# Turning the A·bias0 column into a row on every partition: DRAM round trip replaced by a TensorE product into PSUM

A Trainium2 kernel in raw Bass, reviewed for correctness before it was run.

## The reference

~~~python
import numpy as np
import jax
import jax.numpy as jnp
def _softmax(x, axis=-1):
    return jax.nn.softmax(x, axis=axis)
def _gelu(x):
    return jax.nn.gelu(x, approximate=True)
def _silu(x):
    return jax.nn.silu(x)
def _sigmoid(x):
    return jax.nn.sigmoid(x)
def _layernorm(x, axis=-1, eps=1e-05):
    m = jnp.mean(x, axis=axis, keepdims=True)
    v = jnp.var(x, axis=axis, keepdims=True)
    return (x - m) / jnp.sqrt(v + eps)
def _scatter_add(tgt, idx, src, axis=0):
    return tgt.at[idx].add(src)
def _segment_sum(src, seg, n):
    return jax.ops.segment_sum(src, seg, n)
kernel_name = 'mk_cond_resid_d2_seqx_r4_ebd33e'
def setup_inputs(seed: int=0):
    np.random.seed(seed)
    _w = jnp.asarray
    def _rec_inputs():
        import jax
        import jax.numpy as jnp
        _rk = jax.random.key(seed)
        x = 7.22e-05 + 1 * jax.random.normal(jax.random.fold_in(_rk, 1), (8, 512, 256), jnp.float32)
        _lenS = 512 - jax.random.randint(jax.random.fold_in(_rk, 7), (8,), 0, max(1, 512 // 4) + 1, jnp.int32)
        _lenS2 = 512 - jax.random.randint(jax.random.fold_in(_rk, 8), (8,), 0, max(1, 512 // 4) + 1, jnp.int32)
        cond_8 = jax.random.uniform(jax.random.fold_in(_rk, 11), (8, 8), jnp.float32, 0.0, 0.999837)
        return (x, cond_8)
    x, cond_8 = _rec_inputs()
    def _L0_cond_setup():
        import jax, jax.numpy as jnp
        import numpy as np
        key = jax.random.key(seed)
        k1, k2, k3, k4, k5 = jax.random.split(key, 5)
        B, N, T, O, G = (32, 64, 256, 256, 8)
        x = jax.random.normal(k1, (B, N, T), dtype=jnp.float32)
        y = jax.random.uniform(k2, (B, G), dtype=jnp.float32)
        weight = jax.random.normal(k3, (G, O, T), dtype=jnp.float32) * (1.0 / np.sqrt(T))
        mask = jax.random.uniform(k4, (O, T), dtype=jnp.float32)
        bias = jax.random.normal(k5, (O,), dtype=jnp.float32)
        return {'x': x, 'y': y, 'weight': weight, 'mask': mask, 'bias': bias}
    _L0_cond_all = _L0_cond_setup()
    _L0_cond_in = {k: v for k, v in _L0_cond_all.items() if k in ('weight', 'mask', 'bias')}
    del _L0_cond_all
    def _L1_cond_setup():
        import jax, jax.numpy as jnp
        import numpy as np
        R = 16
        ALPHA = 32.0
        SCALING = ALPHA / R
        key = jax.random.key(seed)
        ks = jax.random.split(key, 6)
        B, T, C, O, E = (16, 375, 256, 256, 8)
        x = jax.random.normal(ks[0], (B, T, C), dtype=jnp.float32)
        w = jax.random.uniform(ks[1], (B, E), dtype=jnp.float32)
        W_base = jax.random.normal(ks[2], (O, C), dtype=jnp.float32) * 0.02
        b_base = jax.random.normal(ks[3], (O,), dtype=jnp.float32) * 0.02
        As = jax.random.normal(ks[4], (E, R, C), dtype=jnp.float32) * 0.02
        Bs = jax.random.normal(ks[5], (E, O, R), dtype=jnp.float32) * 0.02
        return {'x': x, 'w': w, 'W_base': W_base, 'b_base': b_base, 'As': As, 'Bs': Bs}
    _L1_cond_all = _L1_cond_setup()
    _L1_cond_in = {k: v for k, v in _L1_cond_all.items() if k in ('W_base', 'b_base', 'As', 'Bs')}
    del _L1_cond_all
    return {'x': x, 'cond_8': cond_8, 'L0_cond_weight': _L0_cond_in['weight'], 'L0_cond_mask': _L0_cond_in['mask'], 'L0_cond_bias': _L0_cond_in['bias'], 'L1_cond_W_base': _L1_cond_in['W_base'], 'L1_cond_b_base': _L1_cond_in['b_base'], 'L1_cond_As': _L1_cond_in['As'], 'L1_cond_Bs': _L1_cond_in['Bs']}
def reference(x, cond_8, L0_cond_weight, L0_cond_mask, L0_cond_bias, L1_cond_W_base, L1_cond_b_base, L1_cond_As, L1_cond_Bs):
    import jax
    import jax.numpy as jnp
    def _L0_cond_ref(x, y, weight, mask, bias):
        import jax, jax.numpy as jnp
        import numpy as np
        masked_w = weight * mask[None, :, :]
        w_bot = jnp.einsum('bg,got->bot', y, masked_w)
        return jnp.einsum('bnt,bot->bno', x, w_bot) + bias
    def _L1_cond_ref(x, w, W_base, b_base, As, Bs):
        import jax, jax.numpy as jnp
        import numpy as np
        R = 16
        ALPHA = 32.0
        SCALING = ALPHA / R
        out = jnp.einsum('btc,oc->bto', x, W_base) + b_base
        h = jnp.einsum('btc,erc->bter', x, As)
        lora = jnp.einsum('bter,eor,be->bto', h, Bs, w)
        return out + lora * SCALING
    x = x + _L0_cond_ref(x, cond_8, L0_cond_weight, L0_cond_mask, L0_cond_bias)
    x = x + _L1_cond_ref(x, cond_8, L1_cond_W_base, L1_cond_b_base, L1_cond_As, L1_cond_Bs)
    return x
_drawn_inputs = setup_inputs
def setup_inputs(seed=0):
    import zlib
    import numpy as np
    out = dict(_drawn_inputs(seed))
    spreads = {}
    factors = {'L1_cond_b_base': 5.545}
    for name, (base, spread) in spreads.items():
        noise = np.random.default_rng([zlib.crc32(name.encode()), seed]).standard_normal(out[name].shape)
        drawn = base * np.exp(spread * noise) if base else spread * noise
        out[name] = jnp.asarray(drawn.astype(out[name].dtype))
    for name, factor in factors.items():
        out[name] = (out[name] * factor).astype(out[name].dtype)
    return out
~~~

## The kernel before

This version passed the check below.

~~~python
import concourse.bass as bass
from concourse import mybir
from contextlib import ExitStack
def conditional_residual_kernel(nc: bass.Bass, head: bass.AP, rest: bass.AP, packs: bass.AP, factors_A: bass.AP,
                                factors_B: bass.AP,
                                base: bass.AP, rows: bass.AP, xT: bass.AP, outT: bass.AP):
    f32 = mybir.dt.float32
    f32r = mybir.dt.float32r
    bf16 = mybir.dt.bfloat16
    ALU = mybir.AluOpType
    ACT = mybir.ActivationFunctionType
    P = 128
    NB, _, XW = xT.shape
    NT = 2
    TOK = XW // NT
    C = base.shape[1] // NT
    H = P
    NG = 8
    TB = P // NG
    KQ = 2
    TQ = KQ * TB
    NQ = C // TQ
    MIXW = P
    EXPW = KQ * C
    PACKW = EXPW + NT * TQ
    SCALING = 32.0 / 16
    SINGLE = 4
    XBUF = 4
    W1BUF = 4
    WARM = 28
    assert packs.shape == (NQ - 1, P, PACKW)
    column = nc.dram_tensor("A_bias0_dram", (P,), f32, kind="Internal").ap()
    OB0, OB1, OA, OBT = NB, NB + NT, NB + 2 * NT, NB + 2 * NT + C
    OBR = (NT + 1) * C
    OCR = OBR + NT * P
    ROWS = OCR + NB * NG
    cut = MIXW + C
    with ExitStack() as ctx:
        def sb(name, shape, dt=f32):
            return ctx.enter_context(nc.sbuf_tensor(name, shape, dt))
        def pb(name, shape):
            return ctx.enter_context(nc.psum_tensor(name, shape, f32))
        def sem(name):
            return ctx.enter_context(nc.semaphore(name))
        packs_sb = sb("packs_sb", [P, MIXW + NQ * PACKW])
        mix = packs_sb[:, 0:MIXW]
        def pack(q):
            at = MIXW + q * PACKW
            return (packs_sb[:, at:at + EXPW].rearrange("p (k c) -> p k c", k=KQ),
                    packs_sb[:, at + EXPW:at + PACKW].rearrange("p (j t) -> p j t", j=NT))
        lora_sb = sb("lora_sb", [P, OBT + C])
        cond_er = lora_sb[:, 0:NB]
        bias0 = lora_sb[:, OB0:OB0 + NT]
        bias1 = lora_sb[:, OB1:OB1 + NT]
        A_er = lora_sb[:, OA:OA + C]
        B_er = lora_sb[:, OBT:OBT + C]
        base_sb = sb("base_sb", [P, NT, C])
        rows_sb = sb("rows_sb", [P, ROWS])
        base_rows = rows_sb[:, 0:NT * C].rearrange("p (j c) -> p j c", j=NT)
        bias0_row = rows_sb[:, NT * C:OBR]
        B_rows = rows_sb[:, OBR:OCR].rearrange("p (j r) -> p j r", j=NT)
        cond_row = rows_sb[:, OCR:ROWS].rearrange("p (b g) -> p b g", b=NB)
        x_sb = sb("x_sb", [P, NB, NT, TOK])
        warm = sb("warm", [P, 128], bf16)
        table_sb = sb("table_sb", [P, 1])
        ident = sb("ident", [P, P])
        row_products = sb("row_products", [P, C])
        A_bias0 = sb("A_bias0", [P, 1])
        bias_sum = sb("bias_sum", [P, NT])
        base_bias0 = sb("base_bias0", [P, NT])
        A_bias0_row = sb("A_bias0_row", [P, P])
        B_products = sb("B_products", [P, NT, P])
        expert_bias = sb("expert_bias", [P, NT, NG])
        cond_products = sb("cond_products", [P, NT, NB, NG])
        low_bias = sb("low_bias", [P, NT, NB])
        bias_sb = sb("bias_sb", [P, NT, NB])
        A_hi = sb("A_hi", [P, C], f32r)
        A_lo = sb("A_lo", [P, C], f32r)
        B_hi = sb("B_hi", [P, NB, C], f32r)
        B_lo = sb("B_lo", [P, NB, C], f32r)
        W1 = sb("W1", [P, W1BUF, NT, C])
        W1_hi = sb("W1_hi", [P, W1BUF, NT, C], f32r)
        W1_lo = sb("W1_lo", [P, W1BUF, NT, C], f32r)
        W0 = sb("W0", [P, NB, NT, C])
        W0_hi = sb("W0_hi", [P, 2, NT, C], f32r)
        W0_lo = sb("W0_lo", [P, 2, NT, C], f32r)
        M_hi = sb("M_hi", [P, 2, NT, C], f32r)
        M_lo = sb("M_lo", [P, 2, NT, C], f32r)
        def diagonal(b):
            return W0[:, b].rearrange("p j (k c) -> p (j k) c", k=NT)[:, 0:2 * NT:NT + 1, :]
        x_hi = sb("x_hi", [P, XBUF, NT, TOK], f32r)
        x_lo = sb("x_lo", [P, XBUF, NT, TOK], f32r)
        out_sb = sb("out_sb", [P, 2, NT, TOK])
        ps_out = [pb(f"ps_out{i}", [P, TOK]) for i in range(2 * NT)]
        ps_merge = [pb(f"ps_merge{i}", [P, NT, C]) for i in range(2)]
        ps_lora = [pb(f"ps_lora{i}", [P, NT, C]) for i in range(2)]
        ps_mix = ps_out
        ps_first = ps_lora + ps_merge
        ps_last = ps_lora[0][:, 0, :]
        ps_row = ps_out[3][:, C:2 * C]
        mix_in, lora_arrived, base_in, rows_in = sem("mix_in"), sem("lora_arrived"), sem("base_in"), sem("rows_in")
        B_arrived = sem("B_arrived")
        pack_in = [sem(f"pack_in{q}") for q in range(NQ)]
        x_in = [sem(f"x_in{b}") for b in range(NB)]
        warm_set, ident_zero, ident_done = sem("warm_set"), sem("ident_zero"), sem("ident_done")
        base_done, dots_done, sums_done, fixed_done = sem("base_done"), sem("dots_done"), sem("sums_done"), sem("fixed_done")
        row_done, written, turned = sem("row_done"), sem("written"), sem("turned")
        bias_done, bhi_done, blo_done = sem("bias_done"), sem("bhi_done"), sem("blo_done")
        ahi_done, alo_done = sem("ahi_done"), sem("alo_done")
        lora_mm, w1_done, w1hi_done, w1lo_done = sem("lora_mm"), sem("w1_done"), sem("w1hi_done"), sem("w1lo_done")
        mix_mm, w0_done, w0hi_done, w0lo_done = sem("mix_mm"), sem("w0_done"), sem("w0hi_done"), sem("w0lo_done")
        ramp_hi, ramp_first, ramp_lo = sem("ramp_hi"), sem("ramp_first"), sem("ramp_lo")
        eye_first, eye_second, eye_done = sem("eye_first"), sem("eye_second"), sem("eye_done")
        merge_mm, mhi_done, mlo_done = sem("merge_mm"), sem("mhi_done"), sem("mlo_done")
        xhi_done, xlo_done = sem("xhi_done"), sem("xlo_done")
        apply_mm = sem("apply_mm")
        out_done = [sem(f"out_done{j}") for j in range(NT)]
        last_done = sem("last_done")
        stored = [[sem(f"stored{i}{j}") for j in range(NT)] for i in range(2)]
        block = ctx.enter_context(nc.Block())
        @block.sync
        def _(sp):
            sp.dma_start(lora_sb[:, 0:OBT], factors_A).then_inc(lora_arrived, 16)
            sp.dma_start(packs_sb[:, 0:cut], head).then_inc(mix_in, 16)
            sp.dma_start(packs_sb[:, cut:MIXW + PACKW], rest).then_inc(pack_in[0], 16)
            for q in range(1, NQ):
                at = MIXW + q * PACKW
                sp.dma_start(packs_sb[:, at:at + PACKW], packs[q - 1]).then_inc(pack_in[q], 16)
            for b in range(NB):
                sp.dma_start(x_sb[:, b], xT[b].rearrange("p (j n) -> p j n", j=NT)).then_inc(x_in[b], 16)
                if b == 0:
                    sp.dma_start(rows_sb[:, :], rows).then_inc(rows_in, 16)
            sp.wait_ge(dots_done, 1)
            sp.dma_start(column.unsqueeze(1), A_bias0[:, :]).then_inc(written, 16)
            sp.wait_ge(written, 16)
            sp.dma_start(A_bias0_row[:, :], column.partition_broadcast(P)).then_inc(turned, 16)
            for b in range(NB):
                for j in range(NT):
                    if b < NB - 1 or j < NT - 1:
                        sp.wait_ge(out_done[j], b + 1)
                        sp.dma_start(outT[b, j], out_sb[:, b % 2, j, :]).then_inc(stored[b % 2][j], 16)
            sp.wait_ge(last_done, 1)
            sp.dma_start(outT[NB - 1, 1, :, 0:TOK // 2],
                         out_sb[:, 1, 1, 0:TOK // 2]).then_inc(stored[1][1], 16)
            sp.wait_ge(out_done[1], NB)
            sp.dma_start(outT[NB - 1, 1, :, TOK // 2:TOK],
                         out_sb[:, 1, 1, TOK // 2:TOK]).then_inc(stored[1][1], 16)
            for i in range(2):
                for j in range(NT):
                    sp.wait_ge(stored[i][j], 16 * (NB // 2 + (i == 1 and j == 1)))
        @block.gpsimd
        def _(pool):
            pool.memset(ident[:, :], 0.0).then_inc(ident_zero, 1)
            pool.wait_ge(ident_zero, 1)
            pool.affine_select(out=ident[:, :], in_=ident[:, :], compare_op=ALU.not_equal, fill=1.0,
                               base=0, pattern=[[-1, P]], channel_multiplier=1).then_inc(ident_done, 1)
            pool.wait_ge(ident_done, 1)
            pool.wait_ge(base_in, 16)
            for j in range(NT):
                diag = base_sb[:, j, j * P:(j + 1) * P]
                pool.tensor_tensor(diag, diag, ident[:, :], ALU.add).then_inc(base_done, 1)
            def w1_lo(b):
                pool.wait_ge(w1hi_done, b + 1)
                if b >= W1BUF:
                    pool.wait_ge(merge_mm, b - W1BUF + 1)
                pool.tensor_tensor(W1_lo[:, b % W1BUF], W1[:, b % W1BUF], W1_hi[:, b % W1BUF].bitcast(f32),
                                   ALU.subtract).then_inc(w1lo_done, 1)
            def w0_lo(b):
                pool.wait_ge(w0hi_done, b - 1)
                pool.wait_ge(merge_mm, b - 1)
                pool.tensor_tensor(W0_lo[:, b % 2], W0[:, b], W0_hi[:, b % 2].bitcast(f32),
                                   ALU.subtract).then_inc(w0lo_done, 1)
            def eye(b):
                pool.tensor_tensor(diagonal(b), diagonal(b), ident[:, :].unsqueeze(1).to_broadcast([P, NT, P]),
                                   ALU.add).then_inc(eye_done, 1)
            w1_lo(0)
            w1_lo(1)
            w1_lo(2)
            pool.wait_ge(w0_done, NQ // 2)
            pool.tensor_tensor(W0[:, 0:2, 0, 0:H], W0[:, 0:2, 0, 0:H], ident[:, :].unsqueeze(1).to_broadcast([P, 2, P]),
                               ALU.add).then_inc(eye_first, 1)
            pool.wait_ge(ramp_hi, 1)
            pool.tensor_tensor(W0_lo[:, :, :, 0:H], W0[:, 0:2, :, 0:H], W0_hi[:, :, :, 0:H].bitcast(f32),
                               ALU.subtract).then_inc(ramp_first, 1)
            w1_lo(3)
            pool.wait_ge(w0_done, NQ)
            pool.wait_ge(xlo_done, 1)
            eye(2)
            eye(3)
            w0_lo(2)
            eye(4)
            w0_lo(3)
            for b in range(4, NB):
                if b + 1 < NB:
                    eye(b + 1)
                w0_lo(b)
                w1_lo(b)
        @block.scalar
        def _(act):
            def b_hi(b):
                nc.scalar.activation(B_hi[:, b], B_er, ACT.Copy,
                                     scale=cond_er[:, b:b + 1]).then_inc(bhi_done, 1)
            def w1_hi(b):
                act.wait_ge(w1_done, b + 1 if b < SINGLE else b // 2 * 2 + 2)
                if b >= W1BUF:
                    act.wait_ge(merge_mm, b - W1BUF + 1)
                nc.scalar.activation(W1_hi[:, b % W1BUF], W1[:, b % W1BUF], ACT.Copy).then_inc(w1hi_done, 1)
            def w0_hi(b):
                act.wait_ge(eye_done, b - 1)
                act.wait_ge(merge_mm, b - 1)
                nc.scalar.activation(W0_hi[:, b % 2], W0[:, b], ACT.Copy).then_inc(w0hi_done, 1)
            def m_hi(b):
                act.wait_ge(merge_mm, b + 1)
                if b >= 2:
                    act.wait_ge(apply_mm, 2 * (b - 1))
                nc.scalar.activation(M_hi[:, b % 2], ps_merge[b % 2][:, :, :], ACT.Copy).then_inc(mhi_done, 1)
            def split_x_hi(b):
                act.wait_ge(x_in[b], 16)
                if b >= XBUF:
                    act.wait_ge(apply_mm, 2 * (b - XBUF + 1))
                nc.scalar.activation(x_hi[:, b % XBUF], x_sb[:, b], ACT.Copy).then_inc(xhi_done, 1)
            def out0(b):
                act.wait_ge(apply_mm, 2 * b + 1)
                if b == 0:
                    act.wait_ge(bias_done, 1)
                if b >= 2:
                    act.wait_ge(stored[b % 2][0], 16 * (b // 2))
                nc.scalar.activation(out_sb[:, b % 2, 0, :], ps_out[b % 2 * NT][:, :], ACT.Identity,
                                     bias=bias_sb[:, 0, b:b + 1]).then_inc(out_done[0], 1)
            act.dma_start(lora_sb[:, OBT:OBT + C], factors_B).then_inc(B_arrived, 16)
            act.wait_ge(warm_set, 1)
            nc.scalar.activation(table_sb[:, :], warm[:, 0:1], ACT.Copy)
            act.dma_start(base_sb[:, :, :], base.rearrange("p (j o) -> p j o", j=NT)).then_inc(base_in, 16)
            act.wait_ge(B_arrived, 16)
            act.wait_ge(lora_arrived, 16)
            for b in range(NB):
                b_hi(b)
            w1_hi(0)
            w1_hi(1)
            w1_hi(2)
            act.wait_ge(eye_first, 1)
            nc.scalar.activation(W0_hi[:, 0:2, :, 0:H], W0[:, 0:2, :, 0:H], ACT.Copy).then_inc(ramp_hi, 1)
            w1_hi(3)
            split_x_hi(0)
            act.wait_ge(rows_in, 16)
            act.wait_ge(w0_done, NQ)
            nc.scalar.activation(ps_row, bias0_row, ACT.Copy).then_inc(row_done, 1)
            for b in range(2):
                act.wait_ge(eye_second, 1)
                nc.scalar.activation(W0_hi[:, b, :, H:C], W0[:, b, :, H:C], ACT.Copy).then_inc(ramp_hi, 1)
            m_hi(0)
            split_x_hi(1)
            w0_hi(2)
            m_hi(1)
            for b in range(NB):
                if b + 3 < NB:
                    w0_hi(b + 3)
                if b + 2 < NB:
                    split_x_hi(b + 2)
                if 4 <= b + 3 < NB:
                    w1_hi(b + 3)
                if b + 2 < NB:
                    m_hi(b + 2)
                out0(b)
            b = NB - 1
            act.wait_ge(apply_mm, 2 * b + 2)
            act.wait_ge(stored[b % 2][1], 16 * (b // 2))
            nc.scalar.activation(out_sb[:, b % 2, 1, 0:TOK // 2], ps_out[b % 2 * NT + 1][:, 0:TOK // 2], ACT.Identity,
                                 bias=bias_sb[:, 1, b:b + 1]).then_inc(last_done, 1)
        @block.vector
        def _(dve):
            nc.vector.memset(warm[:, :], 0.0).then_inc(warm_set, 1)
            def b_lo(b):
                dve.wait_ge(bhi_done, b + 1)
                nc.vector.scalar_tensor_tensor(out=B_lo[:, b], in0=B_er, scalar=cond_er[:, b:b + 1],
                                               in1=B_hi[:, b].bitcast(f32),
                                               op0=ALU.mult, op1=ALU.subtract).then_inc(blo_done, 1)
            def w1(b):
                dve.wait_ge(lora_mm, b + 1)
                nc.vector.tensor_tensor(W1[:, b], ps_first[b][:, :, :], base_sb[:, :, :],
                                        ALU.add).then_inc(w1_done, 1)
            def w1_pair(b):
                dve.wait_ge(lora_mm, SINGLE + (b - SINGLE) // 2 + 1)
                dve.wait_ge(w1lo_done, b - W1BUF + 2)
                at = b % W1BUF
                for j in range(NT):
                    nc.vector.tensor_tensor(W1[:, at:at + 2, j, :], ps_lora[j][:, :, :],
                                            base_sb[:, j, :].unsqueeze(1).to_broadcast([P, 2, C]),
                                            ALU.add).then_inc(w1_done, 1)
            def w0(q):
                dve.wait_ge(mix_mm, q + 1)
                dve.wait_ge(pack_in[q], 16)
                ts = slice(q * TQ, (q + 1) * TQ)
                nc.vector.tensor_tensor(
                    W0[:, :, :, ts].rearrange("p b j t -> p j b t"),
                    ps_mix[q % 4][:, :].rearrange("p (j b t) -> p j b t", j=NT, t=TQ),
                    pack(q)[1].unsqueeze(2).to_broadcast([P, NT, NB, TQ]),
                    ALU.mult).then_inc(w0_done, 1)
            def split_x_lo(b):
                dve.wait_ge(xhi_done, b + 1)
                if b >= XBUF:
                    dve.wait_ge(apply_mm, 2 * (b - XBUF + 1))
                nc.vector.tensor_tensor(x_lo[:, b % XBUF], x_sb[:, b], x_hi[:, b % XBUF].bitcast(f32),
                                        ALU.subtract).then_inc(xlo_done, 1)
            def m_lo(b):
                dve.wait_ge(mhi_done, b + 1)
                if b >= 2:
                    dve.wait_ge(apply_mm, 2 * (b - 1))
                nc.vector.tensor_tensor(M_lo[:, b % 2], ps_merge[b % 2][:, :, :], M_hi[:, b % 2].bitcast(f32),
                                        ALU.subtract).then_inc(mlo_done, 1)
            def out1(b):
                dve.wait_ge(apply_mm, 2 * b + 2)
                if b >= 2:
                    dve.wait_ge(stored[b % 2][1], 16 * (b // 2))
                nc.vector.tensor_scalar(out_sb[:, b % 2, 1, :], ps_out[b % 2 * NT + 1][:, :],
                                        bias_sb[:, 1, b:b + 1], None, ALU.add).then_inc(out_done[1], 1)
            def dot(row, out):
                return nc.vector.tensor_tensor_reduce(out=row_products[:, :], in0=row, in1=ps_row, scale=1.0,
                                                      scalar=0.0, op0=ALU.mult, op1=ALU.add, accum_out=out)
            def ramp_low(b):
                dve.wait_ge(ramp_hi, b + 2)
                nc.vector.tensor_tensor(W0_lo[:, b, :, H:C], W0[:, b, :, H:C], W0_hi[:, b, :, H:C].bitcast(f32),
                                        ALU.subtract).then_inc(ramp_lo, 1)
            dve.wait_ge(lora_arrived, 16)
            nc.vector.tensor_scalar(A_hi[:, :], A_er, SCALING, None, ALU.mult).then_inc(ahi_done, 1)
            dve.wait_ge(ahi_done, 1)
            nc.vector.scalar_tensor_tensor(out=A_lo[:, :], in0=A_er, scalar=SCALING, in1=A_hi[:, :].bitcast(f32),
                                           op0=ALU.mult, op1=ALU.subtract).then_inc(alo_done, 1)
            dve.wait_ge(B_arrived, 16)
            for b in range(4):
                b_lo(b)
            dve.wait_ge(base_done, NT)
            w1(0)
            b_lo(4)
            b_lo(5)
            w1(1)
            w0(0)
            w1(2)
            w0(1)
            w0(2)
            w0(3)
            w1(3)
            w0(4)
            w0(5)
            w0(6)
            w0(7)
            dve.wait_ge(w0_done, NQ)
            nc.vector.tensor_tensor(W0[:, 0:2, 1, H:C], W0[:, 0:2, 1, H:C], ident[:, :].unsqueeze(1).to_broadcast([P, 2, P]),
                                    ALU.add).then_inc(eye_second, 1)
            b_lo(6)
            ramp_low(0)
            ramp_low(1)
            split_x_lo(0)
            dve.wait_ge(row_done, 1)
            dve.wait_ge(rows_in, 16)
            dot(A_er, A_bias0[:, :]).then_inc(dots_done, 1)
            m_lo(0)
            b_lo(7)
            nc.vector.tensor_tensor(bias_sum[:, :], bias0, bias1, ALU.add).then_inc(fixed_done, 1)
            m_lo(1)
            split_x_lo(1)
            dve.wait_ge(dots_done, 1)
            for j in range(NT):
                dve.wait_ge(dots_done, 1 + j)
                dot(base_rows[:, j, :], base_bias0[:, j:j + 1]).then_inc(dots_done, 1)
            split_x_lo(2)
            m_lo(2)
            dve.wait_ge(turned, 16)
            nc.vector.scalar_tensor_tensor(out=B_products[:, :, :], in0=A_bias0_row[:, :].unsqueeze(1).to_broadcast([P, NT, P]),
                                           scalar=SCALING, in1=B_rows, op0=ALU.mult, op1=ALU.mult).then_inc(sums_done, 1)
            dve.wait_ge(sums_done, 1)
            nc.vector.tensor_reduce(expert_bias[:, :, :], B_products[:, :, :].rearrange("p j (g r) -> p j g r", g=NG),
                                    mybir.AxisListType.X, ALU.add).then_inc(sums_done, 1)
            dve.wait_ge(sums_done, 2)
            nc.vector.tensor_tensor(cond_products[:, :, :, :], expert_bias[:, :, :].unsqueeze(2).to_broadcast([P, NT, NB, NG]),
                                    cond_row.unsqueeze(1).to_broadcast([P, NT, NB, NG]), ALU.mult).then_inc(sums_done, 1)
            dve.wait_ge(sums_done, 3)
            nc.vector.tensor_reduce(low_bias[:, :, :], cond_products[:, :, :, :],
                                    mybir.AxisListType.X, ALU.add).then_inc(sums_done, 1)
            dve.wait_ge(dots_done, 1 + NT)
            dve.wait_ge(fixed_done, 1)
            dve.wait_ge(sums_done, 4)
            for j in range(NT):
                last = nc.vector.tensor_scalar(bias_sb[:, j, :], low_bias[:, j, :], base_bias0[:, j:j + 1],
                                               bias_sum[:, j:j + 1], ALU.add, ALU.add)
            last.then_inc(bias_done, 1)
            dve.wait_ge(bias_done, 1)
            for b in range(1, NB):
                out1(b - 1)
                if 1 < b < NB - 1:
                    split_x_lo(b + 1)
                    m_lo(b + 1)
                if b == 1 or b == 3:
                    w1_pair(b + 3)
            b = NB - 1
            dve.wait_ge(apply_mm, 2 * b + 3)
            dve.wait_ge(stored[b % 2][1], 16 * (b // 2))
            nc.vector.tensor_scalar(out_sb[:, b % 2, 1, TOK // 2:TOK], ps_last,
                                    bias_sb[:, 1, b:b + 1], None, ALU.add).then_inc(out_done[1], 1)
        @block.tensor
        def _(pe):
            def product(out, terms, lo_ready=None, mid_ready=None):
                for n, (hi_l, _, hi_r, _) in enumerate(terms):
                    nc.tensor.matmul(out, hi_l, hi_r, start=(n == 0), stop=False)
                if mid_ready is not None:
                    pe.wait_ge(*mid_ready)
                for hi_l, _, _, lo_r in terms:
                    nc.tensor.matmul(out, hi_l, lo_r, start=False, stop=False)
                if lo_ready is not None:
                    pe.wait_ge(*lo_ready)
                for n, (_, lo_l, hi_r, _) in enumerate(terms):
                    mm = nc.tensor.matmul(out, lo_l, hi_r, start=False, stop=(n == len(terms) - 1))
                return mm
            def lora_first():
                def term(b, j, left, right, first=False, last=False):
                    return nc.tensor.matmul(ps_lora[b][:, j, :], left[:, j * P:(j + 1) * P], right[:, b],
                                            start=first, stop=last)
                pe.wait_ge(ahi_done, 1)
                pe.wait_ge(bhi_done, 1)
                term(0, 0, A_hi, B_hi, first=True)
                pe.wait_ge(alo_done, 1)
                term(0, 0, A_lo, B_hi)
                pe.wait_ge(bhi_done, 2)
                term(1, 0, A_hi, B_hi, first=True)
                term(1, 0, A_lo, B_hi)
                pe.wait_ge(blo_done, 1)
                term(0, 0, A_hi, B_lo, last=True)
                term(0, 1, A_hi, B_hi, first=True)
                term(0, 1, A_lo, B_hi)
                term(0, 1, A_hi, B_lo, last=True).then_inc(lora_mm, 1)
                pe.wait_ge(blo_done, 2)
                term(1, 0, A_hi, B_lo, last=True)
                term(1, 1, A_hi, B_hi, first=True)
                term(1, 1, A_lo, B_hi)
                term(1, 1, A_hi, B_lo, last=True).then_inc(lora_mm, 1)
            def lora(b):
                pe.wait_ge(blo_done, b + 1)
                for j in range(NT):
                    cols = slice(j * P, (j + 1) * P)
                    mm = product(ps_first[b][:, j, :],
                                 [(A_hi[:, cols], A_lo[:, cols], B_hi[:, b], B_lo[:, b])])
                mm.then_inc(lora_mm, 1)
            def lora_pair(b):
                pe.wait_ge(blo_done, b + 2)
                pe.wait_ge(w1_done, b)
                both = slice(b, b + 2)
                for j in range(NT):
                    cols = slice(j * P, (j + 1) * P)
                    mm = product(ps_lora[j][:, :, :], [(A_hi[:, cols], A_lo[:, cols], B_hi[:, both], B_lo[:, both])])
                mm.then_inc(lora_mm, 1)
            def mixed(q):
                if q == 0:
                    pe.wait_ge(mix_in, 16)
                else:
                    pe.wait_ge(pack_in[q], 16)
                if q >= 4:
                    pe.wait_ge(w0_done, q - 3)
                dst = ps_mix[q % 4][:, :].rearrange("p (j b k t) -> p j b k t", j=NT, k=KQ, t=TB)
                for k in range(KQ):
                    if q == 0 and k == 1:
                        pe.wait_ge(pack_in[0], 16)
                    for j in range(NT):
                        mm = nc.tensor.matmul(dst[:, j, :, k, :], pack(q)[0][:, k, j * P:(j + 1) * P], mix,
                                              start=True, stop=True)
                mm.then_inc(mix_mm, 1)
            def merge_half(b, i, lo_ready):
                rows = slice(i * P, (i + 1) * P)
                return product(ps_merge[b % 2][:, i, :],
                               [(W0_hi[:, b % 2, j, rows], W0_lo[:, b % 2, j, rows],
                                 W1_hi[:, b % W1BUF, j], W1_lo[:, b % W1BUF, j]) for j in range(NT)], lo_ready)
            def merge(b):
                pe.wait_ge(w0hi_done, b - 1)
                pe.wait_ge(w1lo_done, b + 1)
                pe.wait_ge(mlo_done, b - 1)
                for i in range(NT):
                    mm = merge_half(b, i, (w0lo_done, b - 1))
                mm.then_inc(merge_mm, 1)
            def apply(b):
                pe.wait_ge(mhi_done, b + 1)
                pe.wait_ge(xhi_done, b + 1)
                m_lo_ready = (mlo_done, b + 1)
                for i in range(NT):
                    if b >= 2:
                        pe.wait_ge(out_done[i], b - 1)
                    if b == 1 and i == 1:
                        pe.wait_ge(dots_done, 1 + NT)
                    cols = slice(i * P, (i + 1) * P)
                    whole = b < NB - 1 or i < NT - 1
                    for n in [slice(0, TOK)] if whole else [slice(0, TOK // 2), slice(TOK // 2, TOK)]:
                        bank = ps_out[b % 2 * NT + i][:, n] if n.start == 0 else ps_last
                        product(bank, [(M_hi[:, b % 2, j, cols], M_lo[:, b % 2, j, cols],
                                        x_hi[:, b % XBUF, j, n], x_lo[:, b % XBUF, j, n]) for j in range(NT)],
                                m_lo_ready if i == 0 else None,
                                (xlo_done, b + 1) if i == 0 else None).then_inc(apply_mm, 1)
            pe.wait_ge(warm_set, 1)
            for _ in range(WARM):
                nc.tensor.matmul(ps_merge[0][:, 0, 0:P], warm[:, :], warm[:, :], start=True, stop=True)
            lora_first()
            lora(2)
            lora(3)
            for q in range(NQ):
                mixed(q)
            for b in range(2):
                pe.wait_ge(ramp_hi, 1)
                pe.wait_ge(w1lo_done, b + 1)
                pe.wait_ge(w1_done, b + 3)
                merge_half(b, 0, (ramp_first, 1))
            lora_pair(4)
            for b in range(2):
                pe.wait_ge(ramp_hi, 2 + b)
                merge_half(b, 1, (ramp_lo, 1 + b)).then_inc(merge_mm, 1)
            pe.wait_ge(w0_done, NQ)
            apply(0)
            for b in range(1, NB):
                if b + 1 < NB:
                    merge(b + 1)
                apply(b)
                if b == 2:
                    lora_pair(6)
def kernel(x, cond_8, L0_cond_weight, L0_cond_mask, L0_cond_bias,
           L1_cond_W_base, L1_cond_b_base, L1_cond_As, L1_cond_Bs):
    import numpy as np
    import concourse.bacc as bacc
    from concourse.bass_utils import run_bass_kernel_spmd
    P = 128
    x, cond, weight, mask, bias0, base, bias1, As, Bs = (
        np.asarray(a) for a in (x, cond_8, L0_cond_weight, L0_cond_mask, L0_cond_bias,
                                L1_cond_W_base, L1_cond_b_base, L1_cond_As, L1_cond_Bs))
    NB, TOK, C = x.shape
    G = weight.shape[0]
    NT = C // P
    TB = P // G
    R = As.shape[1]
    def halves(a):
        return np.ascontiguousarray(a.reshape(NT, P, -1).transpose(1, 0, 2).reshape(P, -1))
    KQ = 2
    TQ = KQ * TB
    NQ = C // TQ
    mix = np.zeros((G, TB, NB, TB), cond.dtype)
    for t in range(TB):
        mix[:, t, :, t] = cond.T
    experts = weight.reshape(G, C, NQ, KQ, TB).transpose(0, 4, 2, 3, 1).reshape(P, NQ, KQ * C)
    masks = mask.reshape(NT, P, NQ, TQ).transpose(1, 2, 0, 3).reshape(P, NQ, NT * TQ)
    packs = np.concatenate([mix.reshape(P, P), np.concatenate([experts, masks], axis=2).reshape(P, -1)], axis=1)
    A_er = As.reshape(G * R, C)
    lora = np.concatenate([np.repeat(cond.T, R, axis=0), halves(bias0[:, None]), halves(bias1[:, None]),
                           A_er, Bs.transpose(0, 2, 1).reshape(G * R, C)], axis=1)
    rows = np.concatenate([halves(base), np.broadcast_to(bias0, (P, C)), halves(Bs.transpose(1, 0, 2)),
                           np.broadcast_to(cond.reshape(-1), (P, NB * G))], axis=1)
    xT = np.ascontiguousarray(x.transpose(0, 2, 1).reshape(NB, NT, P, TOK).transpose(0, 2, 1, 3).reshape(NB, P, NT * TOK))
    cut = P + C
    first = P + packs.shape[1] // NQ - P // NQ
    arrays = {"head": packs[:, :cut], "rest": packs[:, cut:first],
              "packs": packs[:, first:].reshape(P, NQ - 1, -1).transpose(1, 0, 2),
              "factors_A": lora[:, :-C], "factors_B": lora[:, -C:], "base": halves(base.T), "rows": rows, "xT": xT}
    arrays = {n: np.ascontiguousarray(a) for n, a in arrays.items()}
    nc = bacc.Bacc("TRN2", target_bir_lowering=False, num_devices=1)
    f32 = mybir.dt.float32
    args = [nc.dram_tensor(f"{n}_dram", a.shape, f32, kind="ExternalInput").ap() for n, a in arrays.items()]
    outT = nc.dram_tensor("outT_dram", (NB, NT, P, TOK), f32, kind="ExternalOutput").ap()
    conditional_residual_kernel(nc, *args, outT)
    r = run_bass_kernel_spmd(nc, [{f"{n}_dram": a for n, a in arrays.items()}], core_ids=[0])
    got = np.asarray(r.results[0]["outT_dram"])
    return np.ascontiguousarray(got.reshape(NB, C, TOK).transpose(0, 2, 1))
~~~

## The change

The fused bias needs the 128-entry column `A_bias0` laid out along the free axis on every partition. Until now it went to a DRAM scratch tensor and came back with a partition broadcast, which costs two dependent DMAs. The change multiplies a free-axis broadcast of the column by the identity on TensorE, so that row n of the contraction puts `A_bias0[n]` in column n of all partitions. The result sits in an unused part of `ps_out[3]`, and VectorE reads it there directly when it forms `B_products`.

~~~diff
--- before.py
+++ after.py
@@ -28,9 +28,8 @@
     XBUF = 4
     W1BUF = 4
     WARM = 28
     assert packs.shape == (NQ - 1, P, PACKW)
-    column = nc.dram_tensor("A_bias0_dram", (P,), f32, kind="Internal").ap()
     OB0, OB1, OA, OBT = NB, NB + NT, NB + 2 * NT, NB + 2 * NT + C
     OBR = (NT + 1) * C
     OCR = OBR + NT * P
     ROWS = OCR + NB * NG
@@ -67,9 +66,8 @@
         row_products = sb("row_products", [P, C])
         A_bias0 = sb("A_bias0", [P, 1])
         bias_sum = sb("bias_sum", [P, NT])
         base_bias0 = sb("base_bias0", [P, NT])
-        A_bias0_row = sb("A_bias0_row", [P, P])
         B_products = sb("B_products", [P, NT, P])
         expert_bias = sb("expert_bias", [P, NT, NG])
         cond_products = sb("cond_products", [P, NT, NB, NG])
         low_bias = sb("low_bias", [P, NT, NB])
@@ -96,17 +94,17 @@
         ps_lora = [pb(f"ps_lora{i}", [P, NT, C]) for i in range(2)]
         ps_mix = ps_out
         ps_first = ps_lora + ps_merge
         ps_last = ps_lora[0][:, 0, :]
+        A_bias0_row = ps_out[3][:, 0:P]
         ps_row = ps_out[3][:, C:2 * C]
         mix_in, lora_arrived, base_in, rows_in = sem("mix_in"), sem("lora_arrived"), sem("base_in"), sem("rows_in")
         B_arrived = sem("B_arrived")
         pack_in = [sem(f"pack_in{q}") for q in range(NQ)]
         x_in = [sem(f"x_in{b}") for b in range(NB)]
         warm_set, ident_zero, ident_done = sem("warm_set"), sem("ident_zero"), sem("ident_done")
         base_done, dots_done, sums_done, fixed_done = sem("base_done"), sem("dots_done"), sem("sums_done"), sem("fixed_done")
-        row_done, written, turned = sem("row_done"), sem("written"), sem("turned")
-        bias_done, bhi_done, blo_done = sem("bias_done"), sem("bhi_done"), sem("blo_done")
+        row_done, turned, bias_done, bhi_done, blo_done = sem("row_done"), sem("turned"), sem("bias_done"), sem("bhi_done"), sem("blo_done")
         ahi_done, alo_done = sem("ahi_done"), sem("alo_done")
         lora_mm, w1_done, w1hi_done, w1lo_done = sem("lora_mm"), sem("w1_done"), sem("w1hi_done"), sem("w1lo_done")
         mix_mm, w0_done, w0hi_done, w0lo_done = sem("mix_mm"), sem("w0_done"), sem("w0hi_done"), sem("w0lo_done")
         ramp_hi, ramp_first, ramp_lo = sem("ramp_hi"), sem("ramp_first"), sem("ramp_lo")
@@ -129,12 +127,8 @@
             for b in range(NB):
                 sp.dma_start(x_sb[:, b], xT[b].rearrange("p (j n) -> p j n", j=NT)).then_inc(x_in[b], 16)
                 if b == 0:
                     sp.dma_start(rows_sb[:, :], rows).then_inc(rows_in, 16)
-            sp.wait_ge(dots_done, 1)
-            sp.dma_start(column.unsqueeze(1), A_bias0[:, :]).then_inc(written, 16)
-            sp.wait_ge(written, 16)
-            sp.dma_start(A_bias0_row[:, :], column.partition_broadcast(P)).then_inc(turned, 16)
             for b in range(NB):
                 for j in range(NT):
                     if b < NB - 1 or j < NT - 1:
                         sp.wait_ge(out_done[j], b + 1)
@@ -364,10 +358,10 @@
                 dve.wait_ge(dots_done, 1 + j)
                 dot(base_rows[:, j, :], base_bias0[:, j:j + 1]).then_inc(dots_done, 1)
             split_x_lo(2)
             m_lo(2)
-            dve.wait_ge(turned, 16)
-            nc.vector.scalar_tensor_tensor(out=B_products[:, :, :], in0=A_bias0_row[:, :].unsqueeze(1).to_broadcast([P, NT, P]),
+            dve.wait_ge(turned, 1)
+            nc.vector.scalar_tensor_tensor(out=B_products[:, :, :], in0=A_bias0_row.unsqueeze(1).to_broadcast([P, NT, P]),
                                            scalar=SCALING, in1=B_rows, op0=ALU.mult, op1=ALU.mult).then_inc(sums_done, 1)
             dve.wait_ge(sums_done, 1)
             nc.vector.tensor_reduce(expert_bias[:, :, :], B_products[:, :, :].rearrange("p j (g r) -> p j g r", g=NG),
                                     mybir.AxisListType.X, ALU.add).then_inc(sums_done, 1)
@@ -483,8 +477,9 @@
                     if b >= 2:
                         pe.wait_ge(out_done[i], b - 1)
                     if b == 1 and i == 1:
                         pe.wait_ge(dots_done, 1 + NT)
+                        pe.wait_ge(sums_done, 1)
                     cols = slice(i * P, (i + 1) * P)
                     whole = b < NB - 1 or i < NT - 1
                     for n in [slice(0, TOK)] if whole else [slice(0, TOK // 2), slice(TOK // 2, TOK)]:
                         bank = ps_out[b % 2 * NT + i][:, n] if n.start == 0 else ps_last
@@ -510,8 +505,12 @@
                 pe.wait_ge(ramp_hi, 2 + b)
                 merge_half(b, 1, (ramp_lo, 1 + b)).then_inc(merge_mm, 1)
             pe.wait_ge(w0_done, NQ)
             apply(0)
+            pe.wait_ge(dots_done, 1)
+            pe.wait_ge(ident_done, 1)
+            nc.tensor.matmul(A_bias0_row, A_bias0[:, :].to_broadcast([P, P]), ident[:, :],
+                             start=True, stop=True).then_inc(turned, 1)
             for b in range(1, NB):
                 if b + 1 < NB:
                     merge(b + 1)
                 apply(b)
~~~

## The check

The check is the build for the chip, then a run in the instruction-level simulator with its race detector on. The run must end, and the outputs must be finite and agree with the reference within bounds. The ways it can end:

A. it passes
B. a data race: two accesses to the same memory (SBUF, PSUM or DRAM) that nothing orders, a PSUM bank conflict among them
C. a semaphore race: a wait that different increments can meet, or an increment or clear that is not ordered with a wait and can change what the wait sees
D. deadlock or hang: instructions wait on each other for ever, whether the build finds the cycle, the simulator stops, or the run times out
E. NaN or inf turns up in an output or on the way
F. wrong values: finite, but they differ from the reference by more than the check allows
G. a read of memory that was never written or still holds another tile's data, or an access out of bounds
H. the build refuses the kernel: no space, an operand or instruction that the hardware rules do not allow, or a check of the builder such as low-precision accumulation
I. the chip stops the program with an error

## The review, before the run

**Layout and numerics.** The new product is `matmul(A_bias0_row, A_bias0.to_broadcast([P, P]), ident)`. With `lhsT[k, m] = A_bias0[k]`, `out[m, n] = sum_k A_bias0[k]·ident[k, n] = A_bias0[n]`, the same row on every partition. Both operands are fp32, as in `mixed`, and the values pass through a 0/1 matrix. The output is 128 columns in one bank. The zero step in the stationary operand is unusual, but no rule shown forbids it.

**Operands of the matmul.**
- `A_bias0` is written by the first `dot`, and PE has `pe.wait_ge(dots_done, 1)`. Safe.
- `ident` is final at `ident_done`, which PE waits for. Pool only reads it afterwards. Safe.

**Consumer.** `dve.wait_ge(turned, 1)` meets a single PE increment. `scalar_tensor_tensor` has one PSUM input (`A_bias0_row`) and one SBUF input (`B_rows`). Before apply(1) overwrites the bank, `pe.wait_ge(sums_done, 1)` proves that the read is over. Safe.

**Earlier contents of `ps_out[3]`.** Mix chunks 3 and 7 were read by w0(3) and w0(7). PE waits `w0_done, NQ`. ACT's write of `ps_row` is ordered by `row_done`, then the first dot, then `dots_done`. Safe.

**Deadlock.** DVE runs m_lo(2) before waiting for `turned`. m_lo(2) needs m_hi(2), which needs merge(2). PE issues the turn, then merge(2), then apply(1), so `sums_done` can reach 1 while PE waits inside apply(1). The waits right before the first dot are `row_done` and `rows_in`, and neither of them, nor anything ahead of it on DVE, needs the turn. No cycle.

**Semaphores.** `dots_done` and `sums_done` are incremented by DVE alone, in a chain of waits. `turned` has one increment. `written` is gone with its user. Safe.

**Written bits.** `start=True` clears the bank's bits, not its data, so `ps_row` keeps its values. apply(1) i=1 starts again with `start=True`. Safe.

**Bank `ps_out[3]` during the turn: the least trusted place.** The tensor is 512 fp32 wide, exactly one 2 KiB bank. `A_bias0_row` is columns 0:128 and `ps_row` is columns 256:512 of that bank, on all 128 partitions. `ps_row` is read by three dots, not one: first `A_er`, then two in the loop `dot(base_rows[:, j, :], ...)`.

The turn waits for `dots_done` 1, so only the first dot is ordered before it. After that dot DVE runs m_lo(0), b_lo(7), bias_sum, m_lo(1) and split_x_lo(1), then dots two and three. Their waits are `mhi_done` 1 and 2, `bhi_done` 8, `xhi_done` 2, and `dots_done` 1 and 2. m_hi(1) depends on `merge_mm` 2, which precedes the turn on PE. None of these depends on `turned`, which DVE first waits for after m_lo(2).

In the other direction PE reaches the turn having seen nothing of DVE later than `mlo_done` 1; `xlo_done` 1 and `dots_done` 1 come before it. So a PE write and two DVE reads in one bank and the same quadrants have no order either way. By rough timing the turn lands a microsecond or so before dot two, but nothing enforces that.

The Trainium skill's PSUM page says that two engines on one bank and quadrant collide even at disjoint columns, and asks for guards by bank. The old code kept that rule: PE first touched this bank again after `pe.wait_ge(dots_done, 1 + NT)`, and the final half-output goes to `ps_last` in another bank while ACT reads `ps_out[3]`. The new write slips in front of the `1 + NT` guard. Waiting for `dots_done` 1 + NT before the turn, or using a free bank, would close it.

A pass remains possible if the detector compares only byte ranges or only overlap in simulated time.

Chances: A 0.24, B 0.66, C 0.01, D 0.02, E 0.01, F 0.01, G 0.01, H 0.03, I 0.01.

Forecast: B.

## The result

The version failed with a data race.

~~~text
PsumBankConflict: PSUM bank conflict (core 0): DVE READ(ps_out3) and the earlier PE WRITE(ps_out3) both use PSUM bank 3, partitions 0-31, and nothing orders them: the earlier instruction is PE instruction #127 and engine DVE is only synchronized with PE instructions through #114. Two engines may not access one 2048-byte PSUM bank within the same 32-partition quadrant at the same time, reads included and whether or not their bytes overlap (here partitions 0-127 on PE and 0-127 on DVE): the bank is one single-ported RAM per partition and the hardware does not arbitrate. On trn2 the NEFF runs to completion and NRT reports TRAINIUM_NC_ERROR_TYPE_PSUM_COLLISION (NRT_EXEC_COMPLETED_WITH_ERR, code 1004), a colliding read can return corrupted data and a colliding Activation or DVE write is mostly dropped; measured for every pairing of a PE write, an Activation read or write and a DVE read or write in one block, clean across quadrants and across banks. Order the two with a semaphore wait, or put them on different banks. (neuron-cc's scheduler fences such pairs, in a pass concourse does not run; Tile serializes the accesses to each PSUM bank.)
Prior Instruction I-630 :  PE Matmult wait:S[ident_done]>=1 out=[dt.float32@ps_out3_set:[[512, 128], [1, 128]]] in=[dt.float32@ident_set:[[128, 128], [1, 128]], dt.float32@A_bias0_set:[[1, 128], [0, 128]]] start_tensor_calc=True stop_tensor_calc=True tile_size=(128, 128) tile_position=(0, 0)  update:S[turned]++1
Current Instruction I-378 : DVE TENSOR_TENSOR_REDUCE wait:S[dots_done]>=1 out=[dt.float32@row_products_set:[[256, 128], [1, 256]], dt.float32@base_bias0_set:[[2, 128], [1, 1]]] in=[dt.float32@rows_sb_set:[[1088, 128], [1, 256]], dt.float32@ps_out3_set+256:[[512, 128], [1, 256]], 0, 1] isa_opcode=174 verify=True op_name=TENSOR_TENSOR_REDUCE rd1_en=True subdim=0 shape=CustomDveShape.TTSS imm2=0.0 row=1 perf_max=0 stateful=False 
~~~

## The repair

A later version passed the same check. Against the failing version:

~~~diff
--- before.py
+++ after.py
@@ -353,7 +353,7 @@
             nc.vector.tensor_tensor(bias_sum[:, :], bias0, bias1, ALU.add).then_inc(fixed_done, 1)
             m_lo(1)
             split_x_lo(1)
-            dve.wait_ge(dots_done, 1)
+            dve.wait_ge(turned, 1)
             for j in range(NT):
                 dve.wait_ge(dots_done, 1 + j)
                 dot(base_rows[:, j, :], base_bias0[:, j:j + 1]).then_inc(dots_done, 1)
~~~

## Why

**The fault.** The change puts a second tenant into a bank whose first tenant is still being read. `A_bias0_row = ps_out[3][:, 0:P]` and `ps_row = ps_out[3][:, C:2 * C]` share one bank. `ps_out[3]` is 512 fp32 wide, which is 2048 bytes per partition.

ACT fills `ps_row` once. DVE reads it three times: `dot(A_er, A_bias0[:, :])`, then `dot(base_rows[:, j, :], ...)` for j = 0 and j = 1.

PE now writes the same bank after `pe.wait_ge(dots_done, 1)`. That wait covers only the first read. The second and third reads have no order with the write:

- PE does not wait for them before the new matmul. Its wait `pe.wait_ge(dots_done, 1 + NT)` stands later, inside `apply(1)`.
- DVE does not wait for the matmul before them. Its first `dve.wait_ge(turned, 1)` stands after both dots, after `split_x_lo(2)` and `m_lo(2)`.

**Reading the message.** The DVE instruction waits on `dots_done>=1`, writes `base_bias0` at no offset and reads `rows_sb` at no offset. That is the dot with j = 0. Its PSUM operand `ps_out3_set+256` is `ps_row`, while the matmul wrote columns 0 to 127. The bytes are disjoint, and the rule is by bank and quadrant.

The two PE numbers can be counted out in matmuls:

- warm-up: 28
- `lora_first`: 12
- `lora(2)` and `lora(3)`: 12
- `mixed`: 8 × 4 = 32
- two `merge_half(b, 0)`: 12
- `lora_pair(4)`: 6
- two `merge_half(b, 1)`: 12

The sum is 114, so #114 is the last merge matmul of b = 1, which raises `merge_mm` to 2. `apply(0)` adds 12, and the new matmul is #127.

DVE knows PE through #114 because `m_lo(1)` waits for `mhi_done` 2, and `m_hi(1)` on ACT waits for `merge_mm` 2. Nothing that DVE executes before the j = 0 dot carries news of #115 to #127.

**The repair.** `dve.wait_ge(turned, 1)` replaces `dve.wait_ge(dots_done, 1)` in front of the loop. The chain is now the first dot, `dots_done` 1, the PE write, `turned` 1, then dots two and three. All three reads are ordered with the write, so this is a real ordering and not a silenced check. The values survive the matmul because `start=True` clears written-bits over the bank, not data outside its output columns.

Dropping the old `dots_done` wait costs nothing, since the loop still has `dve.wait_ge(dots_done, 1 + j)`. The later wait on `turned` before `B_products` is now redundant.

The new wait closes no cycle. Before it, DVE has already issued all that PE needs from it to reach the turn, the first dot, `m_lo(0)`, `split_x_lo(0)` and `ramp_low` included. The passing run agrees.

**Not part of the fault.** The zero-step operand, the identity product, the removed DRAM scratch and the guard `pe.wait_ge(sums_done, 1)` all stay as they were in the passing version. That guard protects a different read, the one that forms `B_products`.

**Not settled.** The checker stopped at the j = 0 dot. The j = 1 dot is unordered by the same argument but is not named. How far apart the two accesses lie in time, in the simulator or on a chip, is not shown.

## On a chip

Yes, if the matmul and one of the two later dots overlap in time: the Trainium skill's page on PSUM reports that a TensorE write and a VectorE access in one bank and quadrant raise `PSUM_COLLISION` (status 1004) even at disjoint columns, and that colliding reads mostly get wrong data, which here would enter `base_bias0` and so the bias. The tool message gives the same status and says that a colliding read can return corrupted data; whether the two would in fact overlap on a chip was not run.

## The review in hindsight

The forecast and the place were right. The deciding step was to count the readers of the old tenant: "`ps_row` is read by three dots, not one". The review then checked the order both ways, listing the waits of dots two and three and finding that none depends on `turned`. It also saw that the new write stands in front of the old `1 + NT` guard.

Two remarks in it are weak. "By rough timing the turn lands a microsecond or so before dot two" has no calculation behind it. The remedy "using a free bank" passes over the allocation: `ps_out`, `ps_merge` and `ps_lora` are 4 + 2 + 2 tensors of one bank each, so all eight are taken and any other bank would need its own ordering.

Its other remedy, waiting for `dots_done` 1 + NT before the turn, would also order the pair, but was not run. The repair that passed holds DVE back instead of PE. The reservation that a detector might compare only byte ranges is answered by the message, which states the rule by bank and quadrant.

## What to carry to other kernels

When a change places a new value in unused columns of a PSUM bank, list every access of every engine to the whole bank, and order each cross-engine pair that shares a 32-partition quadrant (here by a semaphore); disjoint columns do not help. Count all reads of the old tenant: a wait that covers the first read leaves the later ones open unless they in turn wait for the new access. If an existing guard already waits for the last reader, check whether the new access has been put in front of it.
